# Order of the row transposes and the gate/up matmuls within a block on the tensor engine, expert stage

A Trainium2 kernel in raw Bass, reviewed for correctness before it was run.

## The reference

~~~python
import numpy as np
import jax
import jax.numpy as jnp
def _softmax(x, axis=-1):
    return jax.nn.softmax(x, axis=axis)
def _gelu(x):
    return jax.nn.gelu(x, approximate=True)
def _silu(x):
    return jax.nn.silu(x)
def _sigmoid(x):
    return jax.nn.sigmoid(x)
def _layernorm(x, axis=-1, eps=1e-05):
    m = jnp.mean(x, axis=axis, keepdims=True)
    v = jnp.var(x, axis=axis, keepdims=True)
    return (x - m) / jnp.sqrt(v + eps)
def _scatter_add(tgt, idx, src, axis=0):
    return tgt.at[idx].add(src)
def _segment_sum(src, seg, n):
    return jax.ops.segment_sum(src, seg, n)
kernel_name = 'mk_perceiver_d1_seqx_r4_138c11'
def setup_inputs(seed: int=0):
    np.random.seed(seed)
    _w = jnp.asarray
    def _rec_inputs():
        import jax
        import jax.numpy as jnp
        _rk = jax.random.key(seed)
        x = -0.0002737 + 0.9994 * jax.random.normal(jax.random.fold_in(_rk, 1), (32, 64, 256), jnp.float32)
        _lenS = 64 - jax.random.randint(jax.random.fold_in(_rk, 7), (32,), 0, max(1, 64 // 4) + 1, jnp.int32)
        _lenS2 = 1601 - jax.random.randint(jax.random.fold_in(_rk, 8), (32,), 0, max(1, 1601 // 4) + 1, jnp.int32)
        _ctx_1024P = jax.random.normal(jax.random.fold_in(_rk, 11), (32, 16, 256), jnp.float32)
        _ctx_1024c = jax.random.dirichlet(jax.random.fold_in(_rk, 511), 0.3 * jnp.ones((16,), jnp.float32), (32, 1601))
        _ctx_1024t = jnp.einsum('bsk,bkd->bsd', _ctx_1024c, _ctx_1024P)
        _ctx_1024t = _ctx_1024t * jax.lax.rsqrt(jnp.mean(jnp.square(_ctx_1024t)) + 1e-12) * 0.953939
        ctx_1024 = 0.000338537 + 0.999827 * (_ctx_1024t + 0.3 * jax.random.normal(jax.random.fold_in(_rk, 611), (32, 1601, 256), jnp.float32))
        return (x, ctx_1024)
    x, ctx_1024 = _rec_inputs()
    def _L0_xattn_setup():
        import jax, jax.numpy as jnp
        import numpy as np
        B, S, D = (4, 512, 256)
        H = 16
        HD = D // H
        SCALE = float(HD) ** 0.5
        def _split_heads(x):
            b, s, _ = x.shape
            return x.reshape(b, s, H, HD).transpose(0, 2, 1, 3)
        key = jax.random.key(seed)
        ks = jax.random.split(key, 12)
        lim = 1.0 / np.sqrt(D)
        def lin(kw, kb, out_d, in_d):
            W = jax.random.uniform(kw, (out_d, in_d), jnp.float32, -lim, lim)
            b = jax.random.uniform(kb, (out_d,), jnp.float32, -lim, lim)
            return (W, b)
        Wq, bq = lin(ks[0], ks[1], D, D)
        Wk, bk = lin(ks[2], ks[3], D, D)
        Wv, bv = lin(ks[4], ks[5], D, D)
        Wp, bp = lin(ks[6], ks[7], D, D)
        return {'query': jax.random.normal(ks[8], (B, S, D), jnp.float32), 'key': jax.random.normal(ks[9], (B, S, D), jnp.float32), 'value': jax.random.normal(ks[10], (B, S, D), jnp.float32), 'Wq': Wq, 'bq': bq, 'Wk': Wk, 'bk': bk, 'Wv': Wv, 'bv': bv, 'Wp': Wp, 'bp': bp}
    _L0_xattn_all = _L0_xattn_setup()
    _L0_xattn_in = {k: v for k, v in _L0_xattn_all.items() if k in ('Wq', 'bq', 'Wk', 'bk', 'Wv', 'bv', 'Wp', 'bp')}
    del _L0_xattn_all
    def _L0_attn_setup():
        import jax, jax.numpy as jnp
        import numpy as np
        EPS = 1e-05
        def layer_norm(x, g, b):
            mu = jnp.mean(x, axis=-1, keepdims=True)
            var = jnp.mean((x - mu) ** 2, axis=-1, keepdims=True)
            return (x - mu) * jax.lax.rsqrt(var + EPS) * g + b
        def quantum_circuit(v):
            return jnp.cumprod(jnp.cos(v), axis=-1)
        key = jax.random.key(seed)
        ks = jax.random.split(key, 8)
        B, T, C, H = (4, 512, 256, 16)
        dk = C // H
        nq_ffn, ffn_dim = (16, 1024)
        return {'x': jax.random.normal(ks[0], (B, T, C), dtype=jnp.float32) * 0.5, 'attn_circuit_params': jax.random.normal(ks[1], (H, dk), dtype=jnp.float32), 'ffn_circuit_params': jax.random.normal(ks[2], (nq_ffn,), dtype=jnp.float32), 'w1': jax.random.normal(ks[3], (ffn_dim, nq_ffn), dtype=jnp.float32) * 0.1, 'b1': jnp.zeros((ffn_dim,), dtype=jnp.float32), 'w2': jax.random.normal(ks[4], (C, ffn_dim), dtype=jnp.float32) * 0.02, 'b2': jnp.zeros((C,), dtype=jnp.float32), 'gamma1': jnp.ones((C,), dtype=jnp.float32), 'beta1': jnp.zeros((C,), dtype=jnp.float32), 'gamma2': jnp.ones((C,), dtype=jnp.float32), 'beta2': jnp.zeros((C,), dtype=jnp.float32)}
    _L0_attn_all = _L0_attn_setup()
    _L0_attn_in = {k: v for k, v in _L0_attn_all.items() if k in ('attn_circuit_params', 'ffn_circuit_params', 'w1', 'b1', 'w2', 'b2', 'gamma1', 'beta1', 'gamma2', 'beta2')}
    del _L0_attn_all
    def _L0_ffn_setup():
        import jax, jax.numpy as jnp
        import numpy as np
        H, I, E_ROUTED, TOP_K = (256, 704, 7, 2)
        B, S = (4, 512)
        def _expert(h, g, u, d):
            return jnp.einsum('...i,hi->...h', jax.nn.silu(h @ g.T) * (h @ u.T), d)
        key = jax.random.key(seed)
        ks = jax.random.split(key, 10)
        sc = 0.02
        return {'x': jax.random.normal(ks[0], (B, S, H), dtype=jnp.float32), 'sg': jax.random.normal(ks[1], (I, H), dtype=jnp.float32) * sc, 'su': jax.random.normal(ks[2], (I, H), dtype=jnp.float32) * sc, 'sd': jax.random.normal(ks[3], (H, I), dtype=jnp.float32) * sc, 'rg': jax.random.normal(ks[4], (E_ROUTED, I, H), dtype=jnp.float32) * sc, 'ru': jax.random.normal(ks[5], (E_ROUTED, I, H), dtype=jnp.float32) * sc, 'rd': jax.random.normal(ks[6], (E_ROUTED, H, I), dtype=jnp.float32) * sc, 'wr': jax.random.normal(ks[7], (E_ROUTED, H), dtype=jnp.float32) * sc, 'rb': jnp.zeros((E_ROUTED,), dtype=jnp.float32)}
    _L0_ffn_all = _L0_ffn_setup()
    _L0_ffn_in = {k: v for k, v in _L0_ffn_all.items() if k in ('sg', 'su', 'sd', 'rg', 'ru', 'rd', 'wr', 'rb')}
    del _L0_ffn_all
    return {'x': x, 'ctx_1024': ctx_1024, 'L0_xattn_Wq': _L0_xattn_in['Wq'], 'L0_xattn_bq': _L0_xattn_in['bq'], 'L0_xattn_Wk': _L0_xattn_in['Wk'], 'L0_xattn_bk': _L0_xattn_in['bk'], 'L0_xattn_Wv': _L0_xattn_in['Wv'], 'L0_xattn_bv': _L0_xattn_in['bv'], 'L0_xattn_Wp': _L0_xattn_in['Wp'], 'L0_xattn_bp': _L0_xattn_in['bp'], 'L0_attn_attn_circuit_params': _L0_attn_in['attn_circuit_params'], 'L0_attn_ffn_circuit_params': _L0_attn_in['ffn_circuit_params'], 'L0_attn_w1': _L0_attn_in['w1'], 'L0_attn_b1': _L0_attn_in['b1'], 'L0_attn_w2': _L0_attn_in['w2'], 'L0_attn_b2': _L0_attn_in['b2'], 'L0_attn_gamma1': _L0_attn_in['gamma1'], 'L0_attn_beta1': _L0_attn_in['beta1'], 'L0_attn_gamma2': _L0_attn_in['gamma2'], 'L0_attn_beta2': _L0_attn_in['beta2'], 'L0_ffn_sg': _L0_ffn_in['sg'], 'L0_ffn_su': _L0_ffn_in['su'], 'L0_ffn_sd': _L0_ffn_in['sd'], 'L0_ffn_rg': _L0_ffn_in['rg'], 'L0_ffn_ru': _L0_ffn_in['ru'], 'L0_ffn_rd': _L0_ffn_in['rd'], 'L0_ffn_wr': _L0_ffn_in['wr'], 'L0_ffn_rb': _L0_ffn_in['rb']}
def reference(x, ctx_1024, L0_xattn_Wq, L0_xattn_bq, L0_xattn_Wk, L0_xattn_bk, L0_xattn_Wv, L0_xattn_bv, L0_xattn_Wp, L0_xattn_bp, L0_attn_attn_circuit_params, L0_attn_ffn_circuit_params, L0_attn_w1, L0_attn_b1, L0_attn_w2, L0_attn_b2, L0_attn_gamma1, L0_attn_beta1, L0_attn_gamma2, L0_attn_beta2, L0_ffn_sg, L0_ffn_su, L0_ffn_sd, L0_ffn_rg, L0_ffn_ru, L0_ffn_rd, L0_ffn_wr, L0_ffn_rb):
    import jax
    import jax.numpy as jnp
    def _L0_xattn_ref(query, key, value, Wq, bq, Wk, bk, Wv, bv, Wp, bp):
        import jax, jax.numpy as jnp
        import numpy as np
        B, S, D = (4, 512, 256)
        H = 16
        HD = D // H
        SCALE = float(HD) ** 0.5
        def _split_heads(x):
            b, s, _ = x.shape
            return x.reshape(b, s, H, HD).transpose(0, 2, 1, 3)
        q = _split_heads(query @ Wq.T + bq)
        k = _split_heads(key @ Wk.T + bk)
        v = _split_heads(value @ Wv.T + bv)
        score = jnp.einsum('bhqd,bhkd->bhqk', q, k) * SCALE
        attn = jax.nn.softmax(score, axis=-1)
        out = jnp.einsum('bhqk,bhkd->bhqd', attn, v)
        out = out.transpose(0, 2, 1, 3).reshape(query.shape[0], query.shape[1], D)
        return out @ Wp.T + bp
    def _L0_attn_ref(x, attn_circuit_params, ffn_circuit_params, w1, b1, w2, b2, gamma1, beta1, gamma2, beta2):
        import jax, jax.numpy as jnp
        import numpy as np
        EPS = 1e-05
        def layer_norm(x, g, b):
            mu = jnp.mean(x, axis=-1, keepdims=True)
            var = jnp.mean((x - mu) ** 2, axis=-1, keepdims=True)
            return (x - mu) * jax.lax.rsqrt(var + EPS) * g + b
        def quantum_circuit(v):
            return jnp.cumprod(jnp.cos(v), axis=-1)
        B, T, C = x.shape
        H, dk = attn_circuit_params.shape
        nq = ffn_circuit_params.shape[0]
        xh = x.reshape(B, T, H, dk)
        attn_out = quantum_circuit(xh).reshape(B, T, C)
        x1 = layer_norm(x + attn_out, gamma1, beta1)
        q = quantum_circuit(x1[..., :nq])
        h = jnp.einsum('btq,fq->btf', q, w1) + b1
        ffn_out = jnp.einsum('btf,cf->btc', jax.nn.relu(h), w2) + b2
        return layer_norm(x1 + ffn_out, gamma2, beta2)
    def _L0_ffn_ref(x, sg, su, sd, rg, ru, rd, wr, rb):
        import jax, jax.numpy as jnp
        import numpy as np
        H, I, E_ROUTED, TOP_K = (256, 704, 7, 2)
        B, S = (4, 512)
        def _expert(h, g, u, d):
            return jnp.einsum('...i,hi->...h', jax.nn.silu(h @ g.T) * (h @ u.T), d)
        shared_out = _expert(x, sg, su, sd)
        logits = x @ wr.T + rb
        probs = jax.nn.softmax(logits, axis=-1)
        scores, idx = jax.lax.top_k(probs, TOP_K)
        scores = scores / scores.sum(axis=-1, keepdims=True)
        w = jnp.sum(scores[..., None] * jax.nn.one_hot(idx, E_ROUTED, dtype=x.dtype), axis=-2)
        out = shared_out
        for e in range(E_ROUTED):
            out = out + w[..., e:e + 1] * _expert(x, rg[e], ru[e], rd[e])
        return out
    x = x + _L0_xattn_ref(_layernorm(x, axis=-1), ctx_1024, ctx_1024, L0_xattn_Wq, L0_xattn_bq, L0_xattn_Wk, L0_xattn_bk, L0_xattn_Wv, L0_xattn_bv, L0_xattn_Wp, L0_xattn_bp)
    x = x + _L0_attn_ref(_layernorm(x, axis=-1), L0_attn_attn_circuit_params, L0_attn_ffn_circuit_params, L0_attn_w1, L0_attn_b1, L0_attn_w2, L0_attn_b2, L0_attn_gamma1, L0_attn_beta1, L0_attn_gamma2, L0_attn_beta2)
    x = x + _L0_ffn_ref(_layernorm(x, axis=-1), L0_ffn_sg, L0_ffn_su, L0_ffn_sd, L0_ffn_rg, L0_ffn_ru, L0_ffn_rd, L0_ffn_wr, L0_ffn_rb)
    return x
_drawn_inputs = setup_inputs
def setup_inputs(seed=0):
    import zlib
    import numpy as np
    out = dict(_drawn_inputs(seed))
    spreads = {'L0_attn_b1': (0.0, 0.401),
     'L0_attn_b2': (0.0, 0.1),
     'L0_attn_gamma1': (1.0, 0.2),
     'L0_attn_beta1': (0.0, 0.1),
     'L0_attn_gamma2': (1.0, 0.2),
     'L0_attn_beta2': (0.0, 0.1),
     'L0_ffn_rb': (0.0, 0.8)}
    factors = {'L0_xattn_bk': 8.0,
     'L0_xattn_bv': 2.671,
     'L0_attn_w1': 3.83,
     'L0_ffn_sg': 3.878,
     'L0_ffn_su': 3.613,
     'L0_ffn_sd': 3.555,
     'L0_ffn_rg': 5.94,
     'L0_ffn_ru': 5.861,
     'L0_ffn_rd': 5.852,
     'L0_ffn_wr': 7.051}
    for name, (base, spread) in spreads.items():
        noise = np.random.default_rng([zlib.crc32(name.encode()), seed]).standard_normal(out[name].shape)
        drawn = base * np.exp(spread * noise) if base else spread * noise
        out[name] = jnp.asarray(drawn.astype(out[name].dtype))
    for name, factor in factors.items():
        out[name] = (out[name] * factor).astype(out[name].dtype)
    return out
~~~

## The kernel before

This version passed the check below.

Parts that the change does not touch are left out, as marked.

~~~python
import numpy as np
from contextlib import ExitStack
import concourse.bass as bass
from concourse import mybir
F32 = mybir.dt.float32
F32R = mybir.dt.float32r
ALU = mybir.AluOpType
ACT = mybir.ActivationFunctionType
AX = mybir.AxisListType
P = 128
B, SQ, D = 32, 64, 256
SK = 1601
H, HD = 16, 16
NC = D // P
PAIRS = H // 2
QK = 4
KQ = 402
SKP = QK * KQ
KLAST = SK - (QK - 1) * KQ
KT = -(-SK // P)
KTL = SK - (KT - 1) * P
TG = -(-KT // 4)
NT = B * SQ // P
KSTEPS = NC * QK
VSTEPS = -(-KT // 2)
STEPS = KSTEPS + VSTEPS
K_ORDER = [("k", i // QK, i % QK) for i in range(KSTEPS)]
V_ORDER = [("v", 2 * i) for i in range(VSTEPS)]
STEP_ORDER = [K_ORDER[0]] + [s for i in range(VSTEPS) for s in (V_ORDER[i], K_ORDER[i + 1])]
SLOT_STEPS = ((0,), (1, 2), (3, 4), (5, 6, 7), (8,), (9, 10), (11, 12), (13, 14))
HALF = PAIRS // NC
STACK = 3 * 32
PIECES = 2
COPIES = 16 * 3 * HALF
SCALE = float(HD) ** 0.5
EPS = 1e-5
FF = 1024
FC = FF // P
E, EI = 7, 704
EC = -(-EI // P)
NEXP = E + 1
TOK = B * SQ
GT = 4
NG = NT // GT
BR = 256
BJ = BR // P
TOPK = 2
NBLK = (TOPK * TOK + E * (BR - 1)) // BR
HEAD = TOK // BR // 2
NALL = NBLK + 2 * HEAD
SLOTS = NBLK * BJ
PLACES = (1 + TOPK * NT) * P
COMBINED_IN = {NALL - 3: range(0, 4), NALL - 2: range(4, 9), NALL - 1: range(9, NT)}
TWO_PI_PARTS = (6.28125, 2.0 * np.pi - 6.28125)
ROUND = 12582912.0
def rows_keys(t):
    return P if t < KT - 1 else KTL
def project_queries(nc, x, wq, bq, ident, q_scr):
    with ExitStack() as ctx:
        sb = lambda n, s, d=F32: ctx.enter_context(nc.sbuf_tensor(n, s, d))
        sem = lambda n: ctx.enter_context(nc.semaphore(n))
# ... lines 62 to 72 left out
        ps_t = ctx.enter_context(nc.psum_tensor("q_pst", [P, 4, 512], F32))
        ps_q = ctx.enter_context(nc.psum_tensor("q_psq", [P, 4, 512], F32))
# ... lines 75 to 180 left out
def cross_attention(nc, ctxT, x, q_scr, wk, bk, wv, bv, wp, rows, ident, x1_scr, x1_mv):
    with ExitStack() as ctx:
        sb = lambda n, s, d=F32: ctx.enter_context(nc.sbuf_tensor(n, s, d))
        ps = lambda n, s: ctx.enter_context(nc.psum_tensor(n, s, F32))
        sem = lambda n: ctx.enter_context(nc.semaphore(n))
# ... lines 186 to 223 left out
        CONSTS = 5
# ... lines 225 to 601 left out
def circuit_ffn(nc, x1_scr, x1_mv, rows, w1, b1, w2, wr, rb, ident, x2_scr, rows_scr, lg):
    with ExitStack() as ctx:
        sb = lambda n, s, d=F32: ctx.enter_context(nc.sbuf_tensor(n, s, d))
        ps = lambda n, s: ctx.enter_context(nc.psum_tensor(n, s, F32))
        sem = lambda n: ctx.enter_context(nc.semaphore(n))
# ... lines 607 to 622 left out
        GROUPS = ((0, 2), (2, 2), (4, 4), (8, 4), (12, 2), (14, 2))
        UNITS = NT // 2
# ... lines 625 to 636 left out
        DVE_ORDER = order(
# ... lines 638 to 642 left out
        ACT_ORDER = order(
# ... lines 644 to 649 left out
        PE_ORDER = order(
# ... lines 651 to 656 left out
        POOL_ORDER = order(
# ... lines 658 to 876 left out
def experts(nc, x2_scr, rows_scr, lg, ys_scr, wgu, wd, ident, tri, counts, out):
    with ExitStack() as ctx:
        sb = lambda n, s, d=F32: ctx.enter_context(nc.sbuf_tensor(n, s, d))
        ps = lambda n, s: ctx.enter_context(nc.psum_tensor(n, s, F32))
        sem = lambda n: ctx.enter_context(nc.semaphore(n))
# ... lines 882 to 887 left out
        values = big[:, KT2 * P:KT2 * (P + 2 * SLOTS)].rearrange("p (c i) -> p c i", i=2 * SLOTS)
        gu_raw, d_raw = sb("e_gur", [P, 2, NC, 2 * EI]), sb("e_dr", [P, 2, EC, D])
        gu_hi, gu_lo = (sb(f"e_gu{n}", [P, 2, NC, 2 * EI], F32R) for n in ("h", "l"))
        d_hi, d_lo = (sb(f"e_d{n}", [P, 2, EC, D], F32R) for n in ("h", "l"))
        silu = sb("e_sg", [P, 2, BR])
        h_hi, h_lo = (sb(f"e_h{n}", [P, 2, EC, BR], F32R) for n in ("h", "l"))
        xb = sb("e_xb", [P, 2, BJ, D])
        x_hi, x_lo = (sb(f"e_x{n}", [P, 2, NC, BR], F32R) for n in ("h", "l"))
# ... lines 896 to 923 left out
        REST = EI - (EC - 1) * P
        HALVES = (slice(0, 3 * 2 * P), slice(3 * 2 * P, 2 * EI))
        LAST = HEAD + NBLK - 1
        SETS = NBLK + 2
# ... lines 928 to 931 left out
        def hidden(s, c):
            bank = ps_gu[:, (EC * s + c) % 4, :]
            return bank[:, 0:BR] if c < EC - 1 else bank[0:REST, BR:2 * BR]
        def slot_of(b, s):
            return s if not shared(b) else 1 if b < HEAD else 0
        TABLE_BLOCK = 2
# ... lines 938 to 988 left out
        def _(pool):
            def split_d(w, s, nth):
# ... lines 991 to 995 left out
                pool.wait_ge(d_hi_done, w + 1)
                for c in range(0, EC, 2):
                    last = nc.gpsimd.tensor_tensor(out=d_lo[:, s, c:c + 2], in0=d_raw[:, s, c:c + 2], in1=d_hi[:, s, c:c + 2].bitcast(F32), op=ALU.subtract)
                last.then_inc(d_split, 1)
# ... lines 1000 to 1028 left out
        def _(dve):
# ... lines 1030 to 1042 left out
            def gate(b, s, c):
                i = EC * b + c
                dve.wait_ge(silu_done, i + 1)
                bank = ps_gu[:, (EC * s + c) % 4, :]
                up = bank[:, BR:2 * BR] if c < EC - 1 else bank[REST:2 * REST, 0:BR]
                nc.vector.tensor_tensor(hidden(s, c), up, silu[0:P if c < EC - 1 else REST, c % 2, :], ALU.mult).then_inc(h_done, 1)
            def split_h(b, s, c):
                i = EC * b + c
                dve.wait_ge(h_hi_done, i + 1)
                r = slice(0, P if c < EC - 1 else REST)
                nc.vector.tensor_tensor(h_lo[r, s, c, :], hidden(s, c), h_hi[r, s, c, :].bitcast(F32), ALU.subtract).then_inc(h_split, 1)
            def combine(t):
# ... lines 1055 to 1100 left out
                v(nc.vector.tensor_tensor(place[:], ranks[:, 0:NT, :], first_blk[:].unsqueeze(1).to_broadcast([P, NT, E]), ALU.add))
                v(nc.vector.tensor_tensor(mine[:].rearrange("p k t e -> p k (t e)"), top[:].rearrange("p k t e -> p k (t e)"),
                                          place[:].rearrange("p t e -> p (t e)").unsqueeze(1).to_broadcast([P, TOPK, NT * E]), ALU.mult))
                v(nc.vector.tensor_reduce(pos[:].rearrange("p k t -> p (k t)"), mine[:].rearrange("p k t e -> p (k t) e"), AX.X, ALU.add))
                v(nc.vector.tensor_scalar(high[:], pos[:], 1.0 / P, 0.5 / P - 0.5, ALU.mult, ALU.add))
                v(nc.vector.tensor_scalar(high[:], high[:], ROUND, None, ALU.add))
                v(nc.vector.tensor_scalar(high[:], high[:], ROUND, None, ALU.subtract))
                ch(nc.vector.scalar_tensor_tensor(out=low[:], in0=high[:], scalar=-float(P), in1=pos[:], op0=ALU.mult, op1=ALU.add))
                nc.vector.tensor_tensor(values[:, :, SLOTS:], iota[:, 0:SLOTS].unsqueeze(1).to_broadcast([P, KT2, SLOTS]),
                                        high[:].rearrange("p k t -> p (k t)").unsqueeze(2).to_broadcast([P, KT2, SLOTS]), ALU.is_equal).then_inc(high_hot, 1)
            def low_ones(z):
                c = slice(z * KT2 // 4, (z + 1) * KT2 // 4)
                if z == 0:
                    ch.wait()
                nc.vector.tensor_tensor(low_hot[:, c, :], iota.unsqueeze(1).to_broadcast([P, KT2 // 4, P]),
                                        low[:].rearrange("p k t -> p (k t)")[:, c].unsqueeze(2).to_broadcast([P, KT2 // 4, P]), ALU.is_equal).then_inc(low_hot_ready, 1)
            def read_table():
                dve.wait_ge(table_split, 1)
                v(nc.vector.scalar_tensor_tensor(out=rowf[:], in0=ps_x[:, 1, 0:SLOTS], scalar=float(P), in1=table_b[:], op0=ALU.mult, op1=ALU.add))
                v(nc.vector.tensor_scalar(spare[:], rowf[:], 0.5, None, ALU.is_lt))
                v(nc.vector.tensor_tensor(spare[:], spare[:], dump, ALU.mult))
                v(nc.vector.tensor_tensor(spare[:], spare[:], rowf[:], ALU.add))
                v(nc.vector.tensor_copy(y_at[:], spare[:]))
                nc.vector.tensor_copy(x_at[:], rowf[:]).then_inc(table_ready, 1)
            route()
            split_rows(0, 0)
            for z in range(2):
                split_gu(0, 1, z)
            plan()
            gate(0, 0, 0)
            def body(it):
                for s in range(2):
                    b = 2 * it + s
                    more = not (b == NALL - 1)
                    new_set = (b + 2 < NALL and set_of(b + 2) != set_of(b + 1))
                    gate(b, s, 1)
                    split_h(b, s, 0)
                    if b == 0:
                        low_ones(0)
                    elif b == TABLE_BLOCK:
                        read_table()
                    gate(b, s, 2)
                    split_h(b, s, 1)
                    if b == 0:
                        low_ones(1)
                    if more:
                        split_rows(b + 1, 1 - s)
                    gate(b, s, 3)
                    split_h(b, s, 2)
                    if b == 0:
                        low_ones(2)
                    gate(b, s, 4)
                    split_h(b, s, 3)
                    if b == 0:
                        low_ones(3)
                    gate(b, s, 5)
                    split_h(b, s, 4)
                    split_h(b, s, 5)
                    if more:
                        gate(b + 1, 1 - s, 0)
                    if new_set:
                        for z in range(2):
                            split_gu(set_of(b + 2), s, z)
                    if shared(b):
                        n = b if b < HEAD else b - NBLK
                        if b == 0:
                            dve.wait_ge(acc_loaded, 16)
                        if b in COMBINED_IN:
                            dve.wait_ge(y_added, n)
                            for t in COMBINED_IN[b]:
                                combine(t)
                            dve.wait_ge(combined, COMBINED_IN[b][-1] + 1)
                        dve.wait_ge(y_filled, b + 1)
                        nc.vector.tensor_tensor(acc[:, BJ * n:BJ * (n + 1), :].rearrange("p j d -> p (j d)"), ps_y[:, s, :],
                                                acc[:, BJ * n:BJ * (n + 1), :].rearrange("p j d -> p (j d)"), ALU.add).then_inc(y_added, 1)
            for it in range(NALL // 2):
                body(it)
        @block.scalar
        def _(act):
            def split_rows(b, s):
                act.wait_ge(x_filled, b + 1)
                nc.scalar.copy(x_hi[:, s].rearrange("p k r -> p (k r)"), ps_x[:, s, :]).then_inc(x_hi_done, 1)
            def split_gu(w, s, z, nth):
                if z == 0:
                    act.wait_ge(gu_loaded[s], 16 * nth)
                cols = HALVES[z]
                nc.scalar.copy(gu_hi[:, s, :, cols], gu_raw[:, s, :, cols]).then_inc(gu_hi_done, 1)
            def gate(b, s, c):
                i = EC * b + c
                act.wait_ge(gu_filled, i + 1)
                if not (i < 2):
                    act.wait_ge(h_done, i - 1)
                r = slice(0, P if c < EC - 1 else REST)
                nc.scalar.activation(silu[r, c % 2, :], ps_gu[r, (EC * s + c) % 4, 0:BR], ACT.Silu).then_inc(silu_done, 1)
            def split_h(b, s, c):
                i = EC * b + c
                act.wait_ge(h_done, i + 1)
                if c == 0 and not (b < 2):
                    act.wait_ge(y_filled, b - 1)
                r = slice(0, P if c < EC - 1 else REST)
                nc.scalar.copy(h_hi[r, s, c, :], hidden(s, c)).then_inc(h_hi_done, 1)
            act.wait_ge(exp_in, 1)
            nc.scalar.activation(pr[:], pr[:], ACT.Exp).then_inc(exp_done, 1)
            split_rows(0, 0)
            for z in range(2):
                split_gu(0, 1, z, 1)
            act.wait_ge(ranks_filled, 1)
            nc.scalar.copy(ranks[:].rearrange("p t e -> p (t e)"), ps_y[:, 0, 0:(NT + 1) * E]).then_inc(ranks_read, 1)
            gate(0, 0, 0)
            def body(it):
                for s in range(2):
                    b = 2 * it + s
                    more = not (b == NALL - 1)
                    new_set = (b + 2 < NALL and set_of(b + 2) != set_of(b + 1))
                    gate(b, s, 1)
                    split_h(b, s, 0)
                    if b == TABLE_BLOCK:
                        act.wait_ge(table_filled, 1)
                        nc.scalar.copy(table_b[:], ps_x[:, 1, SLOTS:2 * SLOTS]).then_inc(table_split, 1)
                    gate(b, s, 2)
                    split_h(b, s, 1)
                    if b == 0:
                        act.wait_ge(high_values, 1)
                        nc.scalar.activation(values[:, :, SLOTS:], values[:, :, SLOTS:].bitcast(F32), ACT.Identity, scale=lane).then_inc(value_ready, 1)
                    if more:
                        split_rows(b + 1, 1 - s)
                    gate(b, s, 3)
                    split_h(b, s, 2)
                    gate(b, s, 4)
                    split_h(b, s, 3)
                    gate(b, s, 5)
                    split_h(b, s, 4)
                    split_h(b, s, 5)
                    if more:
                        gate(b + 1, 1 - s, 0)
                    if new_set:
                        for z in range(2):
                            split_gu(set_of(b + 2), s, z, it + s)
                    if not shared(b):
                        act.wait_ge(y_filled, b + 1)
                        if not (b < HEAD + 2):
                            act.wait_ge(y_stored[s], 16 * BJ * (it - HEAD // 2))
                        nc.scalar.copy(yb[:, s].rearrange("p j d -> p (j d)"), ps_y[:, s, :]).then_inc(y_copied, 1)
            for it in range(NALL // 2):
                body(it)
        @block.tensor
        def _(pe):
            def three(out, a, b, start, stop):
                nc.tensor.matmul(out, a[0], b[0], start=start, stop=False)
                nc.tensor.matmul(out, a[0], b[1], start=False, stop=False)
                return nc.tensor.matmul(out, a[1], b[0], start=False, stop=stop)
            def turn_rows(b, s):
                if shared(b):
                    pe.wait_ge(rows_loaded[s], 16 * BJ * ((b if b < HEAD else b - NBLK) // 2 + 1))
                else:
                    pe.wait_ge(rows_gathered[s], 16 * BJ * ((b - HEAD) // 2 + 1))
                if b == TABLE_BLOCK + 1:
                    pe.wait_ge(table_ready, 1)
                if not (b < 2):
                    pe.wait_ge(x_split, b - 1)
                for k in range(NC):
                    for j in range(BJ):
                        mm = nc.tensor.transpose(ps_x[:, s, k * BR + j * P:k * BR + (j + 1) * P], xb[:, s, j, k * P:(k + 1) * P], id_sb[:])
                mm.then_inc(x_filled, 1)
            def gate_up(b, s, c):
                i = EC * b + c
                if not (i < 4):
                    pe.wait_ge(h_split, i - 3)
                bank, w = ps_gu[:, (EC * s + c) % 4, :], slot_of(b, s)
                for half in range(2 if c < EC - 1 else 1):
                    cols = slice((2 * c + half) * P, (2 * c + half + 1) * P)
                    for k in range(NC):
                        mm = three(bank[:, half * BR:(half + 1) * BR], [z[:, w, k, cols] for z in (gu_hi, gu_lo)],
                                   [z[:, s, k, :] for z in (x_hi, x_lo)], k == 0, k == NC - 1)
                mm.then_inc(gu_filled, 1)
            def start_block(b, s):
                pe.wait_ge(gu_split, 2 * set_of(b) + 2)
                pe.wait_ge(x_split, b + 1)
                gate_up(b, s, 0)
            def down(b, s):
                pe.wait_ge(d_split, set_of(b) + 1)
                if b < 2:
                    pe.wait_ge(ranks_read, 1)
                elif shared(b - 2):
                    pe.wait_ge(y_added, b - 1 if b - 2 < HEAD else b - 1 - NBLK)
                else:
                    pe.wait_ge(y_copied, b - 1 - HEAD)
                w = slot_of(b, s)
                for j in range(BJ):
                    for c in range(EC):
                        if j == 0:
                            pe.wait_ge(h_split, EC * b + c + 1)
                        r = slice(0, P if c < EC - 1 else REST)
                        mm = three(ps_y[:, s, j * D:(j + 1) * D], [z[r, s, c, j * P:(j + 1) * P] for z in (h_hi, h_lo)],
                                   [z[r, w, c, :] for z in (d_hi, d_lo)], c == 0, c == EC - 1)
                mm.then_inc(y_filled, 1)
            def body(it):
                for s in range(2):
                    b = 2 * it + s
                    more = not (b == NALL - 1)
                    gate_up(b, s, 1)
                    gate_up(b, s, 2)
                    if more:
                        turn_rows(b + 1, 1 - s)
                    for c in range(3, EC):
                        gate_up(b, s, c)
                    if more:
                        start_block(b + 1, 1 - s)
                    down(b, s)
                    if b == TABLE_BLOCK - 1:
                        fill_table()
            def fill_table():
                pe.wait_ge(low_hot_ready, 4)
                pe.wait_ge(value_ready, 1)
                for c in range(KT2):
                    mm = nc.tensor.matmul(ps_x[:, 1, 0:2 * SLOTS], low_hot[:, c, :], values[:, c, :], start=(c == 0), stop=(c == KT2 - 1))
                mm.then_inc(table_filled, 1)
            pe.wait_ge(plan_loaded, 16 * 3)
            turn_rows(0, 0)
            pe.wait_ge(taken_ready, 1)
            for d in range(NT + 1):
                mm = nc.tensor.matmul(ps_y[:, 0, 0:(NT + 1) * E], (one_sb if d else tri_sb)[:], taken[:, NT - d:2 * NT - d + 1, :].rearrange("p t e -> p (t e)"),
                                      start=(d == 0), stop=(d == NT))
            mm.then_inc(ranks_filled, 1)
            start_block(0, 0)
            for it in range(NALL // 2):
                body(it)
def build(nc, ins, out):
    def scratch(name, shape):
        return nc.dram_tensor(name, shape, F32, kind="Internal").ap()
    q_scr = scratch("q_scr", [2, D, TOK])
    x1_scr, x2_scr = (scratch(n, [NT, P, D]) for n in ("x1_scr", "x2_scr"))
    rows_scr, ys_scr = scratch("rows_scr", [PLACES, D]), scratch("ys_scr", [PLACES + SLOTS * P, D])
    project_queries(nc, ins["x"], ins["wq"], ins["bq"], ins["ident"], q_scr)
    with nc.sbuf_tensor("x1_mv", [P, NT, 2], F32) as x1_mv:
        cross_attention(nc, ins["ctxT"], ins["x"], q_scr, ins["wk"], ins["bk"], ins["wv"], ins["bv"], ins["wp"],
                        ins["rows"], ins["ident"], x1_scr, x1_mv)
        with nc.sbuf_tensor("logits", [P, NT, E], F32) as lg:
            circuit_ffn(nc, x1_scr, x1_mv, ins["rows"], ins["w1"], ins["b1"], ins["w2"], ins["wr"], ins["rb"], ins["ident"],
                        x2_scr, rows_scr, lg)
            experts(nc, x2_scr, rows_scr, lg, ys_scr, ins["wgu"], ins["wd"], ins["ident"], ins["tri"], ins["counts"], out)
def kernel(**inputs):
    import concourse.bacc as bacc
    from concourse.bass_utils import run_bass_kernel_spmd as run
    a = {k: np.asarray(v) for k, v in inputs.items()}
    chunked = lambda m: np.ascontiguousarray(m.reshape(m.shape[0] // P, P, -1).transpose(1, 0, 2))
    wide = lambda r: np.broadcast_to(r, (P,) + r.shape)
    ctx = a["ctx_1024"]
    ctx = np.concatenate([ctx, np.repeat(ctx[:, -1:], SKP - SK, axis=1)], axis=1)
    pad = EC * P - EI
    def gate_up(g, u):
        cut = EI - EI % P
        g, u = (np.concatenate([s[None], r]).transpose(0, 2, 1) for s, r in (g, u))
        whole = np.stack([z[:, :, :cut].reshape(NEXP, D, -1, P) for z in (g, u)], axis=3).reshape(NEXP, D, -1)
        w = np.concatenate([whole, g[:, :, cut:], u[:, :, cut:]], axis=2)
        return w.reshape(NEXP, NC, P, 2 * EI).transpose(0, 2, 1, 3)
    wd = np.concatenate([a["L0_ffn_sd"][None], a["L0_ffn_rd"]]).transpose(0, 2, 1)
    wd = np.pad(wd, ((0, 0), (0, pad), (0, 0))).reshape(NEXP, EC, P, D).transpose(0, 2, 1, 3)
    data = {
        "x": a["x"].reshape(NT, P, D),
        "ctxT": ctx.transpose(0, 2, 1).reshape(B, NC, P, SKP).transpose(0, 2, 1, 3),
        "wq": chunked(a["L0_xattn_Wq"].T), "bq": a["L0_xattn_bq"].reshape(NC, P).T,
        "wk": chunked(a["L0_xattn_Wk"].T), "bk": a["L0_xattn_bk"].reshape(NC, P).T,
        "wv": chunked(a["L0_xattn_Wv"].T), "bv": a["L0_xattn_bv"].reshape(NC, P).T,
        "wp": chunked(a["L0_xattn_Wp"].T),
        "rows": wide(np.stack([a["L0_xattn_bp"], a["L0_attn_gamma1"], a["L0_attn_beta1"], a["L0_attn_b2"],
                               a["L0_attn_gamma2"], a["L0_attn_beta2"]])),
        "w1": np.tile(a["L0_attn_w1"].T, (3, 1)), "b1": a["L0_attn_b1"].reshape(FC, P).T, "w2": chunked(a["L0_attn_w2"].T),
        "wr": chunked(a["L0_ffn_wr"].T), "rb": wide(a["L0_ffn_rb"]),
        "wgu": gate_up((a["L0_ffn_sg"], a["L0_ffn_rg"]), (a["L0_ffn_su"], a["L0_ffn_ru"])), "wd": wd,
        "tri": np.triu(np.ones((P, P), np.float32), 1),
        "counts": np.concatenate([wide(np.arange(P, dtype=np.float32)), np.arange(P, dtype=np.float32)[:, None],
                                  PLACES + P * np.arange(SLOTS, dtype=np.float32) + np.arange(P, dtype=np.float32)[:, None],
                                  wide(E + 1 - np.arange(E, dtype=np.float32))], axis=1),
        "ident": np.eye(P, dtype=np.float32),
    }
    nc = bacc.Bacc("TRN2", target_bir_lowering=False, num_devices=1)
    ins = {}
    for name in data:
        data[name] = np.ascontiguousarray(data[name])
        ins[name] = nc.dram_tensor("in_" + name, data[name].shape, mybir.dt.from_np(data[name].dtype), kind="ExternalInput").ap()
    out = nc.dram_tensor("out", (NT, P, D), F32, kind="ExternalOutput").ap()
    build(nc, ins, out)
    r = run(nc, [{"in_" + k: v for k, v in data.items()}], core_ids=[0])
    return r.results[0]["out"].reshape(B, SQ, D)
~~~

## The change

In the expert stage, the tensor engine's per-block program now issues the transposes of the next block's rows first and then runs the current block's remaining gate/up chunks 1 to 5 in one unbroken loop. The next block's rows therefore reach PSUM earlier, which gives ScalarE and VectorE more time to split them into high and low parts before `start_block(b + 1, 1 - s)` needs them. The arithmetic, the buffers and the semaphore counts stay as they were, and only the position of `turn_rows` in the tensor queue moves.

~~~diff
--- before.py
+++ after.py
@@ -1297,13 +1297,11 @@
             def body(it):
                 for s in range(2):
                     b = 2 * it + s
                     more = not (b == NALL - 1)
-                    gate_up(b, s, 1)
-                    gate_up(b, s, 2)
                     if more:
                         turn_rows(b + 1, 1 - s)
-                    for c in range(3, EC):
+                    for c in range(1, EC):
                         gate_up(b, s, c)
                     if more:
                         start_block(b + 1, 1 - s)
                     down(b, s)
~~~

## The check

The check is the build for the chip, then a run in the instruction-level simulator with its race detector on. The run must end, and the outputs must be finite and agree with the reference within bounds. The ways it can end:

A. it passes
B. a data race: two accesses to the same memory (SBUF, PSUM or DRAM) that nothing orders, a PSUM bank conflict among them
C. a semaphore race: a wait that different increments can meet, or an increment or clear that is not ordered with a wait and can change what the wait sees
D. deadlock or hang: instructions wait on each other for ever, whether the build finds the cycle, the simulator stops, or the run times out
E. NaN or inf turns up in an output or on the way
F. wrong values: finite, but they differ from the reference by more than the check allows
G. a read of memory that was never written or still holds another tile's data, or an access out of bounds
H. the build refuses the kernel: no space, an operand or instruction that the hardware rules do not allow, or a check of the builder such as low-precision accumulation
I. the chip stops the program with an error

## The review, before the run

Only the tensor queue's order changes. In block b, `turn_rows(b + 1, 1 - s)` used to follow `gate_up(b, s, 1)` and `gate_up(b, s, 2)`, and now it precedes both. Every wait inside `turn_rows` must therefore be satisfiable with only chunk 0 of block b issued. EC = 6, HEAD = 4 and TABLE_BLOCK = 2.

**Waits in `turn_rows`**

- `pe.wait_ge(x_split, b - 1)`, called for block b+1, needs x_split >= b. `start_block(b, s)` already waited for `x_split, b + 1`. This is safe.
- `rows_loaded` and `rows_gathered` come from DMA queues whose code is partly omitted. The load into `xb[:, 1 - s]` has to wait for the transposes of block b-1, which lie far back in the tensor queue. No dependence on chunks 1 or 2 of block b is visible.
- `if b == TABLE_BLOCK + 1: pe.wait_ge(table_ready, 1)` applies to block 3, so it is reached in body b = 2, s = 0. It protects `ps_x[:, 1]`, which holds the routing table written by `fill_table()` at the end of block 1. This is the doubtful place.

**Who raises `table_ready`**

The only visible increment is the last line of VectorE's `read_table()`, called in VectorE's body for b = 2 after `gate(b, s, 1)` and `split_h(b, s, 0)`.

- VectorE's `gate(2, 0, 1)` has i = 6·2 + 1 = 13 and waits for silu_done >= 14.
- ScalarE's `gate(2, 0, 1)` runs `act.wait_ge(gu_filled, i + 1)`, so it needs gu_filled >= 14.
- `read_table` also waits for `table_split`. ScalarE raises it in block 2 only after that same `gate(b, s, 1)`.

**What the tensor queue has issued by then**

Block 0 gives 6 increments of `gu_filled`, block 1 gives 6, and `start_block(2, 0)` gives chunk 0 of block 2. The total is 13.

The fourteenth is `gate_up(2, 0, 1)`, which now stands behind `turn_rows(3, 1)`. TensorE waits for `table_ready`, VectorE waits for silu_done 14, ScalarE waits for gu_filled 14, and the matmul that would supply it is behind TensorE's own wait. The cycle closes with no other visible source for any of the three semaphores.

Under the old order, chunks 1 and 2 came first, so gu_filled reached 15 before the wait. ScalarE and VectorE could then pass chunk 1, copy and read the table, and release TensorE. With ScalarE's and VectorE's order as it is, the table block needs `turn_rows(3, 1)` to stand behind `gate_up(2, 0, 1)`.

**Can something fail earlier, in blocks 0 or 1?**

- Block 0 issues `turn_rows(1, 1)` into `ps_x[:, 1]`, which has no earlier visible user in this stage. Block 1 issues `turn_rows(2, 0)` into `ps_x[:, 0]`, and its readers are covered by the `x_split` wait.
- ScalarE's rewrite of `x_hi[:, 1 - s]` waits for `x_filled`. Its previous readers on TensorE, block b-1's matmuls, precede those transposes in the tensor queue, so the early move opens no race with them.
- `fill_table` writes `ps_x[:, 1]` after `start_block(1, 1)` waited for `x_split`, and its inputs `low_hot_ready` and `value_ready` come from block 0. Its order is unchanged.
- `gate_up` waits on `h_split, i - 3`, for earlier chunks only. The `ps_gu` four-bank rotation is unchanged.
- `down` and its `ps_y` guards (`ranks_read`, `y_added`, `y_copied`) keep their place.

Shapes, dtypes, accumulation flags and numerics are untouched. The build has nothing new to refuse, unless it detects the wait cycle itself, which is the same kind of failure.

The place that deserves the least trust is the `table_ready` wait for block 3, now placed ahead of `gate_up(2, 0, 1)`. The run should stop at block 2 with TensorE, ScalarE and VectorE all waiting.

Chances: A 2%, B 1%, C 0.5%, D 95%, E 0.3%, F 0.5%, G 0.3%, H 0.3%, I 0.1%.

Forecast: D

## The result

The version deadlocked.

~~~text
DeadlockException: Deadlock detected!
simulate(): machine quiescent with 17 timeline(s) still parked — deadlock:
  core 0 I-25110: parked on SemWait { wait: SyncWait { sync_type: semaphore, id: 231, ant_name: Some("e_tbr"), wait_mode: sem_ge_imm, wait_value: Some(1), wait_reg: None }, receive_overhead_ns: 8 }
  core 0 I-25743: parked on SemWait { wait: SyncWait { sync_type: semaphore, id: 240, ant_name: Some("e_sd"), wait_mode: sem_ge_imm, wait_value: Some(14), wait_reg: None }, receive_overhead_ns: 7 }
  core 0 I-25745: parked on DeviceAcquire { device: Engine { engine: DVE, component: WAIT_STAGE }, role: OTHER, parts: DeviceParts { mask: 65535, mode: 0 } }
  core 0 I-25747: parked on DeviceAcquire { device: Engine { engine: DVE, component: WAIT_STAGE }, role: OTHER, parts: DeviceParts { mask: 65535, mode: 0 } }
  core 0 I-25749: parked on DeviceAcquire { device: Engine { engine: DVE, component: WAIT_STAGE }, role: OTHER, parts: DeviceParts { mask: 65535, mode: 0 } }
  core 0 I-25751: parked on DeviceAcquire { device: Engine { engine: DVE, component: WAIT_STAGE }, role: OTHER, parts: DeviceParts { mask: 65535, mode: 0 } }
  core 0 I-25753: parked on DeviceAcquire { device: Engine { engine: DVE, component: WAIT_STAGE }, role: OTHER, parts: DeviceParts { mask: 65535, mode: 0 } }
  core 0 I-25755: parked on DeviceAcquire { device: Engine { engine: DVE, component: WAIT_STAGE }, role: OTHER, parts: DeviceParts { mask: 65535, mode: 0 } }
  core 0 I-25757: parked on DeviceAcquire { device: Engine { engine: DVE, component: WAIT_STAGE }, role: OTHER, parts: DeviceParts { mask: 65535, mode: 0 } }
  core 0 I-25759: parked on DeviceAcquire { device: Engine { engine: DVE, component: WAIT_STAGE }, role: OTHER, parts: DeviceParts { mask: 65535, mode: 0 } }
  core 0 I-25767: parked on DeviceAcquire { device: Engine { engine: DVE, component: ISSUE_QUEUE }, role: OTHER, parts: DeviceParts { mask: 65535, mode: 0 } }
  core 0 I-26731: parked on SemWait { wait: SyncWait { sync_type: semaphore, id: 239, ant_name: Some("e_gf"), wait_mode: sem_ge_imm, wait_value: Some(14), wait_reg: None }, receive_overhead_ns: 4 }
  core 0 I-28104: parked on SemWait { wait: SyncWait { sync_type: semaphore, id: 231, ant_name: Some("e_tbr"), wait_mode: sem_ge_imm, wait_value: Some(1), wait_reg: None }, receive_overhead_ns: 12 }
  core 0 I-31577: parked on SemWait { wait: SyncWait { sync_type: semaphore, id: 233, ant_name: Some("e_gs"), wait_mode: sem_ge_imm, wait_value: Some(4), wait_reg: None }, receive_overhead_ns: 0 }
~~~

## The repair

A later version passed the same check. Against the failing version:

~~~diff
--- before.py
+++ after.py
@@ -1292,21 +1292,26 @@
                             pe.wait_ge(h_split, EC * b + c + 1)
                         r = slice(0, P if c < EC - 1 else REST)
                         mm = three(ps_y[:, s, j * D:(j + 1) * D], [z[r, s, c, j * P:(j + 1) * P] for z in (h_hi, h_lo)],
                                    [z[r, w, c, :] for z in (d_hi, d_lo)], c == 0, c == EC - 1)
                 mm.then_inc(y_filled, 1)
             def body(it):
                 for s in range(2):
                     b = 2 * it + s
                     more = not (b == NALL - 1)
-                    if more:
+                    early = b > TABLE_BLOCK + 1
+                    if more and early:
                         turn_rows(b + 1, 1 - s)
-                    for c in range(1, EC):
+                    gate_up(b, s, 1)
+                    gate_up(b, s, 2)
+                    if more and not early:
+                        turn_rows(b + 1, 1 - s)
+                    for c in range(3, EC):
                         gate_up(b, s, c)
                     if more:
                         start_block(b + 1, 1 - s)
                     down(b, s)
                     if b == TABLE_BLOCK - 1:
                         fill_table()
             def fill_table():
                 pe.wait_ge(low_hot_ready, 4)
                 pe.wait_ge(value_ready, 1)
~~~

## Why

**Fault.** In the failing version, `turn_rows(b + 1, 1 - s)` stands ahead of every `gate_up` call in the tensor engine's `body`. For b = 2 that is `turn_rows(3, 1)`, the only call that meets `if b == TABLE_BLOCK + 1: pe.wait_ge(table_ready, 1)`, since TABLE_BLOCK is 2.

**Code order on the three engines, block 2**

- TensorE: the waiter is `pe.wait_ge(table_ready, 1)` inside `turn_rows(3, 1)`. After it in the same queue comes `gate_up(2, 0, 1)`, which ends in `mm.then_inc(gu_filled, 1)`.
- ScalarE: the waiter is `act.wait_ge(gu_filled, i + 1)` in `gate(2, 0, 1)`. After it come that chunk's increment of `silu_done` and, later, the copy into `table_b` that raises `table_split`.
- VectorE: the waiter is `dve.wait_ge(silu_done, i + 1)` in `gate(2, 0, 1)`. After it comes `read_table()`, whose last line raises `table_ready`.

**Count.** EC is 6, so chunk 1 of block 2 has i = 13 and both waits ask for 14. Blocks 0 and 1 give 12 increments of `gu_filled`, and `start_block(2, 0)` gives the thirteenth. The fourteenth stands behind TensorE's own wait.

So TensorE waits for VectorE, VectorE waits for ScalarE, and ScalarE waits for TensorE. The table product itself is not missing: `fill_table()` is issued at the end of block 1.

**The message.** The report shows `e_gf` parked at 14, `e_sd` at 14 and `e_tbr` at 1. The declarations are left out, but names and values match `gu_filled`, `silu_done` and `table_ready`. The lines parked on the DVE's WAIT_STAGE and ISSUE_QUEUE fit instructions held up behind the stuck VectorE wait.

**Repair.** With `early = b > TABLE_BLOCK + 1`, blocks 0 to 3 again issue `gate_up(b, s, 1)` and `gate_up(b, s, 2)` before `turn_rows`. At b = 2 `gu_filled` can then reach 15 before TensorE waits. ScalarE and VectorE pass chunk 1, the table is copied and read, and `table_ready` is raised.

This cures the cycle. The wait stays in place and still keeps block 3's transposes off `ps_x[:, 1]` until the table has been read. The early order survives for b of 4 and above, and that version passed.

Only the late order at b = 2 is needed against this cycle. In the failing run, blocks 0 and 1 ran early and the parked values show that ScalarE and VectorE got past them. Nothing shown proves that block 3 must be late. `early = b != TABLE_BLOCK` would also break this cycle by the visible code, but it was not run, and the rows that block 3's call waits for come from lines left out. The change of `range(1, EC)` to `range(3, EC)` merely follows from naming chunks 1 and 2 separately.

**Not settled.** Two instructions are parked on `e_tbr`. One must be TensorE; the other belongs to lines left out. The wait on `e_gs` for 4 is also unplaced. If `e_gs` is `gu_split`, it fits the `split_gu` calls at the end of VectorE's `body`, which lie behind the stuck wait, but `set_of` and that increment are left out. The message counts 17 timelines and prints 14.

## On a chip

Yes: the same waits stand in the three engines' instruction streams, and nothing in the code shown can supply the fourteenth `gu_filled`, so the run would hang until the runtime's timeout. This rests on the code and on the Trainium skill's "Debugging Trainium Hangs", which names an unsatisfiable set of semaphore waits as a usual cause of a kernel hang. It was not run on a chip.

## The review in hindsight

The review was right, in the letter and in the mechanism. The deciding step was to take the one wait inside the moved call whose condition holds for a single block, find its only visible increment in `read_table()`, and ask what VectorE must pass first. The count "The total is 13" against a wait for 14 closed the cycle, and the tool printed the two waits at that value, 14 on `e_gf` and 14 on `e_sd`.

It also tested blocks 0 and 1 for an earlier failure and found none, which agrees with a run that stopped at block 2's waits. It left the omitted lines open where it relied on them, as with the row loads, so no real flaw stands out. The extra parked waits on `e_tbr` and `e_gs` could not be traced from the lines printed.

## What to carry to other kernels

When a call moves earlier in an in-order engine queue, list every wait inside it, including those under a condition that holds for one trip only. For each, trace back to the increment and ask whether anything on that path needs work that now stands behind the call. Do this with real semaphore values for the special trip: here one block out of the loop deadlocked while the earlier ones ran. A repair must break the cycle for the trip where the path leads back, for example by restoring the old order there; for the other trips the early position still needs its own check of what the call reads and overwrites.
